# A change to a kernel

A Trainium2 kernel in raw Bass. Each change is traced through the code before it is run; then its result is given, and at the end why.

## The inputs

From the reference program:

~~~python
kernel_name = 'mk_hybrid_d1_jaxref_r4_308dd6'
~~~

The reference program's inputs, by name, type and shape:

~~~text
L0_attn_a_x: float32 [2, 1024, 512]
L0_attn_a_w_qkv: float32 [512, 8192]
L0_attn_a_w_z: float32 [512, 4096]
L0_attn_a_w_b: float32 [512, 32]
L0_attn_a_w_a: float32 [512, 32]
L0_attn_a_conv_w: float32 [4, 8192]
L0_attn_a_dt_bias: float32 [32]
L0_attn_a_A_log: float32 [32]
L0_attn_a_norm_w: float32 [128]
L0_attn_a_w_out: float32 [4096, 512]
L0_attn_b_A_log: float32 [512, 16]
L0_attn_b_x_proj_w: float32 [32, 512]
L0_attn_b_x_proj_b: float32 [32]
L0_attn_b_dt_proj_w: float32 [512, 512]
L0_attn_b_dt_proj_b: float32 [512]
L0_attn_b_out_proj_w: float32 [512, 512]
L0_attn_b_out_proj_b: float32 [512]
L0_ffn_gate_up_packed: int32 [2816, 64]
L0_ffn_gate_up_scales: float16 [4, 2816]
L0_ffn_down_packed: int32 [512, 176]
L0_ffn_down_scales: float16 [11, 512]
~~~

## The kernel

This version passes the check below. Parts that the changes do not touch are left out, as marked.

~~~python
from contextlib import ExitStack
import math
import concourse.bass as bass
from concourse import mybir
F32 = mybir.dt.float32
F16 = mybir.dt.float16
I32 = mybir.dt.int32
ALU = mybir.AluOpType
ACT = mybir.ActivationFunctionType
AX = mybir.AxisListType
P = 128
BANK = 512
B, T, D = 2, 1024, 512
KT = D // P
HK, HV, DK = 16, 32, 128
REP = HV // HK
# ... lines 17 to 21 left out
NC = T // P
NH = T // BANK
HALF = NC // 2
INNER = 1408
GU = 2 * INNER
OT, IT, HT = GU // P, INNER // P, D // P
# ... lines 28 to 33 left out
def signals(nc, ctx, names):
    return {name: ctx.enter_context(nc.semaphore(name)) for name in names.split()}
def sbuf(nc, ctx, name, shape, dt=F32):
    return ctx.enter_context(nc.sbuf_tensor(name, shape, dt))
def constants(nc, ctx):
# ... lines 39 to 44 left out
    bias = sbuf(nc, ctx, "bias_cols", [P, 4])
    on = signals(nc, ctx, "const_pool const_fold")
    cut = lambda t: t[:, :].rearrange("p (q w) -> p q w", w=BASE)
    def make(e):
        made = 0
# ... lines 50 to 53 left out
        def select(ap, pattern, op, base, mult, value):
# ... lines 55 to 57 left out
            e.affine_select(out=ap, in_=ap, pattern=pattern, compare_op=op, fill=value, base=base,
                            channel_multiplier=mult).then_inc(on["const_pool"], 1)
# ... lines 60 to 73 left out
    def fold(e):
        e.wait_ge(on["const_pool"], CONST_STEPS)
        for name, t, first, step in (("strict_even", "strict", 0, 2), ("strict_odd", "strict", 1, 2),
                                     ("base_ident", "ident", 0, 1)):
            folded = cut(c[t])[:, first::step, :].rearrange("p q w -> p w q")
            e.tensor_reduce(c[name][:, :], folded, AX.X, ALU.add).then_inc(on["const_fold"], 1)
        halves = c["block_mask"][:, :].rearrange("p (a w) -> p a w", a=2)
        e.tensor_tensor(slot_mask[:, :], halves[:, 0, :], halves[:, 1, :], ALU.add).then_inc(on["const_fold"], 1)
        odd = cut(c["block_mask"])[:, 1::2, :].rearrange("p q w -> p w q")
        e.tensor_reduce(neg_odd[:, :], odd, AX.X, ALU.add).then_inc(on["const_fold"], 1)
        e.wait_ge(on["const_fold"], 5)
        e.tensor_scalar(neg_odd[:, :], neg_odd[:, :], -1.0, None, ALU.mult).then_inc(on["const_fold"], 1)
        e.wait_ge(on["const_fold"], 6)
    def wait_folded(e):
        e.wait_ge(on["const_fold"], 6)
    c["make"], c["wait_made"], c["fold"], c["wait_folded"] = make, wait_made, fold, wait_folded
    c["slot_mask"], c["neg_odd"] = slot_mask, neg_odd
# ... lines 91 to 102 stand in the diff
K, Q, V0, V1 = range(4)
def unit_at(slot, first):
    n, k = divmod(slot - first, PER_UNIT)
    return (n if 0 <= n < UNITS else None), k
def unit_at_only(slot, offset):
    n, k = unit_at(slot, offset)
    return n if k == 0 else None
ATTENTION_SIGNALS = """
# ... lines 111 to 114 left out
    oT_pe wout_pe
    taps rate ln_a xnT softplus_a e_gc gc_rows raw tap3 silu ss_copy ln norm_exp chunk_exp decay_exp v_evict q_state k_scaled
    u_copy squares z_evict z_silu rstd_ln rstd oT_copy inv_neg invT
    stats xn gate_in softplus g_in gc gates conv col_beta decay_sub lT a_weight base inv_dve resid state o_add
    gate x_add
    pad inv_zero select k_weight mask square o_square o_factor o_scaled
"""
def attention(nc, ctx, c, banks, dram, x_in, x_out):
    on = signals(nc, ctx, ATTENTION_SIGNALS)
    with ExitStack() as st:
        sb = lambda name, shape: sbuf(nc, st, name, shape)
        x = sb("x", [P, NC, D])
        xnT = sb("xnT", [P, B, KT, T])
        six, moments, rstd = sb("six", [P, NC, 6]), sb("moments", [P, NC, 2]), sb("rstd", [P, NC])
# ... lines 129 to 131 left out
        norm_w = sb("norm_w", [P, 1])
        w_qkv = sb("w_qkv", [P, 2, KT, P])
        w_z = sb("w_z_unit", [P, 2, KT, REP * P])
        w_out = sb("w_out_unit", [P, 2, REP, D])
# ... lines 136 to 144 left out
        invT = sb("invT", [P, NC, REP, P])
# ... lines 146 to 148 left out
        off = sb("off", [P, NC, P // 2])
        o = sb("o", [P, O_RING, REP, P])
        z = sb("z", [P, NC, REP, P])
        o_rstd = sb("o_rstd", [P, 2, NC, REP])
# ... lines 153 to 159 stand in the diff
        n_gate = NC * 2 * HV
        gate = z_flat[:, 0:n_gate].rearrange("p (c h) -> p c h", c=NC)
        gate_tail = z_flat[:, n_gate:2 * n_gate].rearrange("p (c h) -> p c h", c=NC)
        g_in_flat = z_flat[:, 2 * n_gate:2 * n_gate + NC * HV]
# ... lines 164 to 173 left out
        o_half = lambda N, a: o[:, (8 * N + HALF * a) % O_RING:(8 * N + HALF * a) % O_RING + HALF, :, :]
        flat = lambda ap: ap.rearrange("p r w -> p (r w)")
        lT_i = lT[:, :, :, :].rearrange("p c r w -> p (c r) w")
        invT_i = lambda a: invT[:, HALF * a:HALF * (a + 1), :, :].rearrange("p c r w -> p (c r) w")
        first_tile = lambda g: (KEY_DIM // P + g, g, 2 * KEY_DIM // P + REP * g, 2 * KEY_DIM // P + REP * g + 1)
        PROJ, ZB, INV, MIX, KB, UB, QB, OB = banks
        inv_ps = INV[:, :].rearrange("p (n w) -> p n w", n=NC)
        pair_ps = MIX[:, :].rearrange("p (c a w) -> p c a w", c=2, a=2)
# ... lines 182 to 187 stand in the diff
        evens = inv[:, :, :].rearrange("p n (s h w) -> p n s h w", s=2, h=2)[:, :, :, 0, :]
        tile_ps = inv_ps[:, :, 0:32]
        evens_ps = tile_ps.rearrange("p n (s w) -> p n s w", s=2)
        def sync(e):
            for k in range(4):
                rows = x_in[0].rearrange("(c p) d -> p c d", p=P)[:, 2 * k:2 * k + 2, :]
                e.dma_start(x[:, 2 * k:2 * k + 2, :], rows).then_inc(on[f"x_load{k}"], 16)
# ... lines 195 to 206 left out
            e.dma_start(norm_w[:, :], dram["norm_w"].rearrange("(p o) -> p o", o=1)).then_inc(on["params"], 16)
# ... lines 208 to 210 left out
            def store_x(N, t):
                e.wait_ge(on["x_add"], 8 * N + t + 1)
                e.dma_start(x_out[N // HK][t * P:(t + 1) * P, :], x[:, t, :]).then_inc(on["x_store"], 16)
            for slot in range(ATTENTION_SLOTS + 1):
# ... lines 215 to 226 left out
                for a in range(2):
                    N = unit_at_only(slot, 3 + 4 * a)
                    if N is not None:
# ... lines 230 to 232 left out
                        rows = dram["gc"][N // HK, REP * g:REP * (g + 1), T // 2 * a:T // 2 * (a + 1)]
                        e.dma_start(decay_half(N, a).rearrange("p r c w -> p r (c w)"),
                                    rows.partition_broadcast(P)).then_inc(on[f"decay{a}{N % 2}"], 16)
# ... lines 236 to 243 left out
                if N is not None:
# ... lines 245 to 248 left out
                    e.dma_start(w_out[:, N % 2, :, :], src).then_inc(on[f"w_out{N % 2}"], 16)
# ... lines 250 to 259 left out
        def tensor(e):
            def g_pair(n, a, pair):
                N = n
                if pair == 1:
                    e.wait_ge(on["a_weight"], 4 * N + 2 * a + 1)
# ... lines 265 to 275 left out
            def sums(N):
                e.wait_ge(on["square"], 2 * N + 2)
                if N > 0:
                    e.wait_ge(on["a_weight"], 4 * N)
# ... lines 280 to 292 left out
            def turn_v(n, group):
# ... lines 294 to 296 left out
                if group == 0:
                    e.wait_ge(on["a_weight"], 4 * N + 2)
# ... lines 299 to 305 left out
            def inverse(n, a, level, part):
# ... lines 307 to 309 left out
                if level == 0 and part == 0:
                    e.wait_ge(on["mask"], H + 1)
                    if H > 0:
                        e.wait_ge(on["invT"], H)
# ... lines 314 to 373 left out
            for slot in range(ATTENTION_SLOTS):
# ... lines 375 to 432 left out
                if n_scan is not None:
# ... lines 434 to 441 left out
                    if t % HALF == 0:
                        e.wait_ge(on["invT"], 2 * N + t // HALF + 1)
                    if at > 0:
                        e.wait_ge(on["o_add"], at)
                    for r in range(REP):
                        rhs = resid[:, r, :] if t > 0 else v_tok[:, N % 2, 0, r, :]
                        made = e.matmul(two(UB, 0)[:, r, :], invT[:, t, r, :], rhs, start=True, stop=True)
                    made.then_inc(on["u_pe"], 1)
                n = unit_at_only(slot, 6)
                if n is not None:
                    sums(n)
                for p in range(2):
                    n = unit_at_only(slot, 10 + p)
                    if n is not None:
                        turn_v(n, 2 * p)
# ... lines 457 to 469 stand in the diff
                    pair, i = divmod(t, 2)
                    if t == 0:
                        e.wait_ge(on[f"w_z{N % 2}"], 16 * (N // 2 + 1))
                    if i == 0 and 4 * N + pair > 0:
                        e.wait_ge(on["z_evict"], 4 * N + pair)
# ... lines 475 to 481 left out
                for a in range(2):
                    n = unit_at_only(slot, 9 + 4 * a)
                    if n is not None:
                        g_pair(n, a, 1)
                if n_scan is not None:
# ... lines 487 to 491 left out
                    if t % HALF == 0:
                        e.wait_ge(on["a_weight"], 4 * N + 2 * (t // HALF) + 2)
                    if t < NC - 1:
                        for r in range(REP):
                            made = e.matmul(two(KB, REP * P)[:, r, :], k_scaled[:, r, :], u[:, r, :],
                                            start=True, stop=True)
                        made.then_inc(on["s_pe"], 1)
                    for r in range(REP):
                        made = e.matmul(two(UB, REP * P)[:, r, :], decay[:, s, r, t, :], u[:, r, :],
                                        start=True, stop=True)
                    made.then_inc(on["a_pe"], 1)
                inverse_step(slot, 1)
                if n_out is not None:
                    N, t = n_out, t_out
# ... lines 506 to 513 stand in the diff
                if n is not None:
                    turn_sums(n)
                for p in range(2):
                    n = unit_at_only(slot, 10 + p)
                    if n is not None:
                        turn_v(n, 2 * p + 1)
                for a in range(2):
                    n = unit_at_only(slot, 8 + 4 * a)
                    if n is not None:
                        g_pair(n, a, 0)
        def scalar(e):
            def norms(N):
                e.wait_ge(on["ss_turned"], N + 1)
                by_token = MIX[:, :].rearrange("p (i t w) -> p i t w", i=2, w=32)[:, :, :, 0]
                e.activation(ln_norm[:, N % 3, :, :], by_token, ACT.Ln, bias=c["eps"]).then_inc(on["ln"], 1)
# ... lines 529 to 531 left out
                e.activation(v_scale[:, :], ln_norm[:, N % 3, K, :], ACT.Exp, scale=0.5).then_inc(on["norm_exp"], 1)
                if N >= 3:
                    e.wait_ge(on["o_scaled"], 2 * (N - 2))
                e.activation(q_square[:, N % 3, :], ln_norm[:, N % 3, Q, :], ACT.Exp, scale=-1.0).then_inc(
                    on["norm_exp"], 1)
                e.activation(q_factor[:, N % 3, :], ln_norm[:, N % 3, Q, :], ACT.Exp, scale=-0.5,
                             bias=c["q_scale"]).then_inc(on["norm_exp"], 1)
            def evict_v(n, group):
# ... lines 540 to 544 left out
                e.wait_ge(on["norm_exp"], 3 * N + 1)
                for i in range(4):
                    t = 4 * q + i
                    made = e.activation(v_tok[:, N % 2, t, r, :], MIX[:, i * P:(i + 1) * P], ACT.Copy,
                                        scale=v_scale[:, t:t + 1])
                made.then_inc(on["v_evict"], 1)
            def silu(n, i):
# ... lines 552 to 558 left out
                e.activation(out, acc, ACT.Silu).then_inc(on["silu"], 1)
            def row_scale(b):
                e.wait_ge(on["stats"], 2 * NC * (b + 1))
                e.activation(rstd[:, :], moments[:, :, 1], ACT.Ln, bias=c["ln_eps"]).then_inc(on["ln_a"], 1)
                e.wait_ge(on["ln_a"], 2 * b + 1)
                e.activation(rstd[:, :], rstd[:, :], ACT.Exp, scale=-0.5).then_inc(on["ln_a"], 1)
            def evict_rows(b, tiles):
                for t in tiles:
                    e.wait_ge(on["xn_turned"], NC * b + t + 1)
                    e.copy(xnT[:, b, :, t * P:(t + 1) * P],
                           (QB, OB)[t % 2][:, :].rearrange("p (j w) -> p j w", w=P)).then_inc(on["xnT"], 1)
# ... lines 570 to 573 left out
            e.copy(conv_w[:, :, :].rearrange("p t n -> p (t n)"), PROJ[:, 0:2 * P]).then_inc(on["taps"], 1)
            evict_rows(0, range(NC))
            e.wait_ge(on["params"], 48)
            e.activation(decay_rate[:, :], decay_rate[:, :], ACT.Exp).then_inc(on["rate"], 1)
            for slot in range(ATTENTION_SLOTS):
# ... lines 579 to 585 left out
                for b in range(B):
                    if slot == GATES[b] + 1:
                        e.wait_ge(on["gc"], b + 1)
                        e.activation(e_gc[:, b, :, :], gc, ACT.Exp).then_inc(on["e_gc"], 1)
# ... lines 590 to 592 left out
                if n_scan is not None:
# ... lines 594 to 596 left out
                    if t > 0:
                        e.wait_ge(on["o_add"], at)
                        for r in range(REP):
                            made = e.activation(q_state[:, r, :], two(QB, 0)[:, r, :], ACT.Copy,
                                                scale=e_gc[:, N // HK, REP * (N % HK) + r, t:t + 1])
                        made.then_inc(on["q_state"], 1)
                    if t % HALF == 0:
                        e.wait_ge(on["k_weight"], 2 * N + t // HALF + 1)
                    if t < NC - 1:
                        for r in range(REP):
                            made = e.activation(k_scaled[:, r, :], QB[:, 2 * P:3 * P], ACT.Copy,
                                                scale=k_weight[:, N % 2, t, r:r + 1])
                        made.then_inc(on["k_scaled"], 1)
                for a in range(2):
                    n = unit_at_only(slot, 5 + 4 * a)
                    if n is not None:
# ... lines 613 to 616 left out
                        e.activation(chunk_decay[:, N % 2, :, HALF * a:HALF * (a + 1)],
                                     decay_half(N, a)[:, :, :, P - 1], ACT.Exp).then_inc(on["chunk_exp"], 1)
                for i in range(4):
                    n = unit_at_only(slot, 2 + 2 * i)
                    if n is not None:
# ... lines 622 to 626 left out
                        elif i == Q and n > 0:
                            e.wait_ge(on["v_turned"], 4 * N - 1)
                        elif i == V0 and n > 0:
                            e.wait_ge(on["v_turned"], 4 * N)
                        elif i == V1:
                            e.wait_ge(on["ss_turned"], N + 1)
                        if p == 0:
                            e.wait_ge(on["pad"], 1)
# ... lines 635 to 641 stand in the diff
                        silu(n_qk, K)
                        silu(n_qk, Q)
                    if n_v is not None:
                        silu(n_v, V0)
                        silu(n_v, V1)
                    if n_z is None:
                        e.preload_act_table_set(EXP_SET)
                n, k = unit_at(slot, 0)
                if n is not None:
# ... lines 651 to 656 left out
                    e.copy(raw[:, i % 2, PAD + h * BANK:PAD + (h + 1) * BANK], PROJ[:, :]).then_inc(on["raw"], 1)
                if slot in (5, 6):
                    evict_rows(1, range(4 * (slot - 5), 4 * (slot - 4)))
                for b in range(B):
# ... lines 661 to 663 left out
                    if slot == GATES[b]:
# ... lines 665 to 667 left out
                        e.activation(gate_tail, gate, ACT.Abs).then_inc(on["softplus_a"], 1)
                        e.wait_ge(on["softplus_a"], 3 * b + 1)
                        e.activation(gate_tail, gate_tail, ACT.Exp, scale=-1.0).then_inc(on["softplus_a"], 1)
                        e.wait_ge(on["softplus_a"], 3 * b + 2)
                        e.activation(gate_tail, gate_tail, ACT.Ln, bias=c["one"]).then_inc(on["softplus_a"], 1)
                if n_scan is not None:
# ... lines 674 to 681 stand in the diff
                    e.wait_ge(on["sums"], n + 1)
                    e.copy(norm_rows(n), MIX[:, :]).then_inc(on["ss_copy"], 1)
                for p in range(2):
                    n = unit_at_only(slot, 10 + p)
                    if n is not None:
                        evict_v(n, 2 * p)
                for a in range(2):
                    n = unit_at_only(slot, INVERSE + 4 * a + 2)
                    if n is not None:
                        H = 2 * n + a
                        e.wait_ge(on["inv_pe"], 6 * H + 5)
# ... lines 693 to 701 stand in the diff
                        N = n
# ... lines 703 to 717 stand in the diff
                    pair = t // 2
                    e.wait_ge(on["z_pe"], 4 * N + pair + 1)
                    if n > 0:
                        e.wait_ge(on["gate"], 2 * (N - 1) + pair // 2 + 1)
                    else:
                        e.wait_ge(on["gc_store"], 32 * B)
                    e.copy(z[:, 2 * pair:2 * pair + 2, :, :].rearrange("p i r w -> p i (r w)"),
                           ZB[:, :].rearrange("p (i w) -> p i w", i=2)).then_inc(on["z_evict"], 1)
                for a in range(2):
                    n = unit_at_only(slot, INVERSE + 4 * a + 2)
                    if n is not None:
                        N = n
                        e.wait_ge(on["inv_pe"], 6 * (2 * N + a) + 6)
                        e.copy(invT_i(a)[0:hp, :, hp:P], inv_ps[0:hp, :, :]).then_inc(on["invT"], 1)
                if n_scan is not None:
# ... lines 733 to 735 left out
                    if at > 0:
                        e.wait_ge(on["squares"], at)
                    if t == 0 and n_scan >= 2:
                        e.wait_ge(on["o_scaled"], 2 * (N - 1))
                    for r in range(REP):
                        made = e.activation(squares[:, r, :], o[:, at % O_RING, r, :], ACT.Square,
                                            accum_out=o_rstd[:, N % 2, t, r:r + 1])
                    made.then_inc(on["squares"], 1)
        def vector(e):
            def evict_pair(n, a, pair):
# ... lines 746 to 754 left out
                e.tensor_tensor(lT[:, t:t + 2, :, :], wide(K), weight, ALU.mult).then_inc(on["lT"], 1)
                e.wait_ge(on["lT"], at + 1)
                e.wait_ge(on["k_weight"], H + 1)
                e.tensor_tensor(weight, wide(Q), weight, ALU.mult).then_inc(on["a_weight"], 1)
            def base_inverse(n, a, section):
# ... lines 760 to 764 left out
                if section == 0:
# ... lines 766 to 772 left out
                    e.tensor_tensor(even, l_quads[:, :, 0:BASE], wide(c["strict_even"]), ALU.mult).then_inc(on["base"], 1)
                    e.tensor_tensor(odd, l_quads[:, :, BASE:2 * BASE], wide(c["strict_odd"]), ALU.mult).then_inc(
# ... lines 775 to 778 left out
                    e.tensor_tensor(n_base[:, :, :], even, odd, ALU.add).then_inc(on["base"], 1)
                    e.wait_ge(on["base"], step + 7)
                    e.tensor_tensor(even, even, odd, ALU.add).then_inc(on["base"], 1)
                done = step + 8
                for j in range(1, BASE - 1):
                    if section == (1 if j < 7 else 2 if j < 11 else 3):
                        lanes = [16 * (lane // 16) + j for lane in range(32)]
                        row, cols = odd[:, :, 0:j], n_base[:, :, 0:j]
                        col = even[:, :, j:j + 1].broadcast_to([P, NC, j])
# ... lines 788 to 790 left out
                        e.tensor_tensor(row, row, col, ALU.mult).then_inc(on["base"], 1)
                        e.wait_ge(on["base"], done + 2)
                        e.tensor_tensor(cols, cols, row, ALU.add).then_inc(on["base"], 1)
                    done += 3
                if section == 3:
                    e.wait_ge(on["base"], done)
                    e.tensor_tensor(n_base[:, :, :], n_base[:, :, :], wide(c["base_ident"]), ALU.add).then_inc(
# ... lines 798 to 801 left out
            def turn_inverse(a):
                for q in (slice(0, hp), slice(hp, P)):
                    e.transpose(invT_i(a)[q, :, q], inv[q, :, :]).then_inc(on["inv_dve"], 1)
            def add_x(slot):
                n, t = unit_at(slot, WOUT)
                if n is not None:
                    at = 8 * n + t
                    e.wait_ge(on["wout_pe"], at + 1)
                    if n == HK:
# ... lines 811 to 817 stand in the diff
                    e.wait_ge(on["xn"], NC * b)
                for t in range(NC):
                    if b == 0 and t % 2 == 0:
                        e.wait_ge(on[f"x_load{t // 2}"], 16)
# ... lines 822 to 827 left out
            def normed_rows(b):
                e.wait_ge(on["stats"], 2 * NC * (b + 1))
                e.wait_ge(on["ln_a"], 2 * b + 2)
                for t in range(NC):
                    e.tensor_scalar(xn(b, t), x[:, t, :] if b == 0 else xn(b, t), moments[:, t, 0:1], rstd[:, t:t + 1],
                                    ALU.subtract, ALU.mult).then_inc(on["xn"], 1)
            def gates_first(b):
# ... lines 835 to 841 left out
                e.tensor_scalar(gate[:, :, 0:HV], gate_ps[:, :, 0:HV], -1.0, None, ALU.mult).then_inc(on["gate_in"], 1)
                e.tensor_tensor(gate[:, :, HV:], gate_ps[:, :, HV:],
                                dt_bias[:, :].unsqueeze(1).broadcast_to([P, NC, HV]), ALU.add).then_inc(
# ... lines 845 to 847 left out
                e.scalar_tensor_tensor(gate, gate, 0.0, gate_tail, ALU.max, ALU.add).then_inc(on["softplus"], 1)
# ... lines 849 to 853 left out
                e.tensor_tensor(g_in, by_head(gate[:, :, HV:]),
                                decay_rate[:, :].unsqueeze(2).broadcast_to([P, HV, NC]), ALU.mult).then_inc(
                    on["g_in"], 1)
            def gates_second(b):
# ... lines 858 to 862 left out
                e.tensor_scalar(gc, sums_ps, -1.0, None, ALU.mult).then_inc(on["gc"], 1)
                e.wait_ge(on["gc"], b + 1)
                e.tensor_tensor(gc_beta[:, b, :, :], gc, by_head(gate[:, :, 0:HV]), ALU.add).then_inc(on["gates"], 1)
                e.wait_ge(on["e_gc"], b + 1)
                e.tensor_scalar(neg_e_gc[:, b, :, :], e_gc[:, b, :, :], -1.0, None, ALU.mult).then_inc(on["gates"], 1)
# ... lines 868 to 870 left out
            for slot in range(ATTENTION_SLOTS):
# ... lines 872 to 882 left out
                if n_scan is not None and t_scan > 0:
# ... lines 884 to 887 left out
                    if t in (1, HALF):
                        e.wait_ge(on["v_evict"], 4 * N + 2 * (t // HALF) + 2)
# ... lines 890 to 899 left out
                for a in range(2):
                    n = unit_at_only(slot, 9 + 4 * a)
                    if n is not None:
                        evict_pair(n, a, 0)
                for a in range(2):
                    n = unit_at_only(slot, 8 + a)
                    if n is not None:
                        N = n
                        if a == 0:
# ... lines 909 to 913 left out
                            norm = ln_norm[:, N % 3, K, :].unsqueeze(1).broadcast_to([P, REP, NC])
                            heads = slice(REP * (n % HK), REP * (n % HK + 1))
                            e.tensor_tensor(col_beta[:, :, :], gc_beta[:, n // HK, heads, :], norm, ALU.add).then_inc(
                                on["col_beta"], 1)
                        e.wait_ge(on["chunk_exp"], 2 * N + a + 1)
                        e.wait_ge(on["col_beta"], N + 1)
                        dec = decay_half(N, a)
# ... lines 921 to 930 stand in the diff
                for i in range(4):
                    n = unit_at_only(slot, 2 + 2 * i)
                    if n is not None:
                        N = n
# ... lines 935 to 938 left out
                        for k, tap in enumerate(range(PAD - 1, -1, -1)):
                            if k > 0:
                                e.wait_ge(on["conv"], 3 * p + k)
                            e.scalar_tensor_tensor(acc, raw[:, i % 2, tap:tap + T], conv_w[:, tap, col:col + 1], acc,
                                                   ALU.mult, ALU.add).then_inc(on["conv"], 1)
                for a in range(2):
                    n = unit_at_only(slot, 11 + 4 * a)
                    if n is not None:
                        base_inverse(n, a, 1)
                for a in range(2):
                    for level in range(2):
                        n = unit_at_only(slot, INVERSE + 4 * a + level)
                        if n is not None:
# ... lines 952 to 955 left out
                            e.tensor_scalar(off[:, :, 0:32], tile_ps, sign, None, ALU.mult).then_inc(on["inv_dve"], 1)
# ... lines 957 to 960 left out
                if n_scan is not None:
                    N, t = n_scan, t_scan
                    at = 8 * N + t
                    if t == 0:
                        e.wait_ge(on["s_pe"], LINKS * N + 1)
                        e.tensor_copy(state[:, :, :], two(KB, REP * P)).then_inc(on["state"], 1)
                    elif t < NC - 1:
                        e.wait_ge(on["s_pe"], LINKS * N + t + 1)
                        if t in (1, HALF):
                            e.wait_ge(on["chunk_exp"], 2 * N + t // HALF + 1)
# ... lines 971 to 977 left out
                    if at >= O_RING:
                        e.wait_ge(on["oT_pe"], at - O_RING + 1)
                    if t == 0:
                        e.tensor_copy(o[:, at % O_RING, :, :], two(UB, REP * P)).then_inc(on["o_add"], 1)
                    else:
                        e.wait_ge(on["q_state"], LINKS * N + t)
                        e.tensor_tensor(o[:, at % O_RING, :, :], two(UB, REP * P), q_state[:, :, :], ALU.add).then_inc(
                            on["o_add"], 1)
                for a in range(2):
                    for level in range(2):
                        n = unit_at_only(slot, INVERSE + 4 * a + level)
                        if n is not None:
# ... lines 990 to 992 left out
                            if level == 0:
                                e.tensor_tensor(evens, evens_ps, evens, ALU.add).then_inc(on["inv_dve"], 1)
                                e.wait_ge(on["inv_dve"], INV_STEPS * H + 3)
                                if n >= 1:
                                    e.wait_ge(on["u_pe"], 8 * (n - 1) + HALF * a + HALF)
# ... lines 998 to 1003 left out
                    n = unit_at_only(slot, 10 + 4 * a)
                    if n is not None:
                        base_inverse(n, a, 0)
                    n = unit_at_only(slot, 11 + 4 * a)
                    if n is not None:
                        base_inverse(n, a, 2)
                    n = unit_at_only(slot, 12 + 4 * a)
                    if n is not None:
                        base_inverse(n, a, 3)
            add_x(ATTENTION_SLOTS - 1)
        def gpsimd(e):
            c["make"](e)
# ... lines 1016 to 1029 stand in the diff
                        N = n
                        e.wait_ge(on["decay_sub"], 2 * N + a + 1)
                        dec = decay_half(N, a)
                        e.affine_select(out=dec, in_=dec, pattern=[[0, REP], [0, HALF], [1, P]], compare_op=ALU.is_ge,
                                        fill=NO_WEIGHT, base=0, channel_multiplier=-1).then_inc(on["select"], 1)
                    n = unit_at_only(slot, 12 + 4 * a)
                    if n is not None:
# ... lines 1037 to 1043 left out
                        block = n_base[:, :, :].unsqueeze(2).broadcast_to([P, NC, 4, BASE])
                        keep = c["slot_mask"][:, :].rearrange("p (q w) -> p q w", w=BASE).unsqueeze(1).broadcast_to(
                            [P, NC, 4, BASE])
                        e.tensor_tensor(blocks, block, keep, ALU.mult).then_inc(on["mask"], 1)
                    n = unit_at_only(slot, (8, 11)[a])
                    if n is not None:
                        N = n
                        e.wait_ge(on["decay_exp"], 2 * N + a + 1)
                        if n >= 2:
                            e.wait_ge(on["k_scaled"], LINKS * (N - 2) + HALF * a + HALF - a)
                        e.tensor_copy(k_weight[:, N % 2, HALF * a:HALF * (a + 1), :],
                                      decay_half(N, a)[:, :, :, P - 1].rearrange("p r c -> p c r")).then_inc(
                            on["k_weight"], 1)
                n = unit_at_only(slot, 5)
                if n is not None:
                    N = n
                    for p in range(2):
# ... lines 1061 to 1078 stand in the diff
            block.vector(vector)
            block.scalar(scalar)
            block.gpsimd(gpsimd)
BLOCKS = B * NH
FLOAT_BITS = -0x7E400000
HALF_POWER = 2.0 ** 63
TILES = BANK // P
# ... lines 1086 to 1089 left out
PIECES = [("up", i, half) for i in range(IT) for half in range(2)] + [("down", k, 0) for k in range(len(DOWN_PIECES))]
# ... lines 1091 to 1098 left out
        at = stage_start(q)
# ... lines 1100 to 1108 left out
        at = RUN_START[R]
# ... lines 1110 to 1121 left out
def second_half(nc, ctx, c, banks, dram, x_in, x_out):
    on = signals(nc, ctx, SECOND_SIGNALS)
    with ExitStack() as st:
        sb = lambda name, shape, dt=F32: sbuf(nc, st, name, shape, dt)
# ... lines 1126 to 1128 left out
        six, moments, rstd = sb("six_f", [P, TILES, 6]), sb("moments_f", [P, TILES, 2]), sb("rstd_f", [P, TILES])
        gate, hidden = sb("gate", [P, BANK]), sb("hidden", [P, 2, BANK])
        squares, rms = sb("squares_f", [P, D]), sb("rms", [P, TILES])
# ... lines 1132 to 1134 left out
        GB, UB, DB, WB, YB = banks[0], banks[1], banks[2:6], banks[6], banks[7]
# ... lines 1136 to 1161 left out
        def silu_gate(e, R, i):
# ... lines 1163 to 1167 left out
            e.activation(gate[:, :], GB[:, :], ACT.Silu).then_inc(on["gate_silu"], 1)
            e.preload_act_table_set(EXP_SET)
        def make_hidden(e, R, i):
# ... lines 1171 to 1175 left out
            e.tensor_tensor(hidden[:, U % 2, :], UB[:, :], gate[:, :], ALU.mult).then_inc(on["hidden"], 1)
        def square_down(e, R):
# ... lines 1178 to 1180 left out
            for t in range(TILES):
                if R > 0 or t > 0:
                    e.wait_ge(on["down_square"], TILES * R + t)
                e.activation(squares[:, :], DB[t][:, :], ACT.Square, accum_out=rms[:, t:t + 1]).then_inc(
                    on["down_square"], 1)
            e.wait_ge(on["down_square"], TILES * (R + 1))
            e.activation(rms[:, :], rms[:, :], ACT.Ln, bias=c["eps"], scale=1.0 / D).then_inc(on["rms_ln"], 1)
            e.wait_ge(on["rms_ln"], 2 * R + 1)
            e.activation(rms[:, :], rms[:, :], ACT.Exp, scale=-0.5).then_inc(on["rms_ln"], 1)
        def add_residual(e, R):
# ... lines 1191 to 1194 left out
            for t in range(TILES):
                row = x[:, q, t, :]
                e.scalar_tensor_tensor(row, DB[t][:, :], rms[:, t:t + 1], row, ALU.mult, ALU.add).then_inc(
# ... lines 1198 to 1212 left out
        def ffn_rstd(e, R):
            e.wait_ge(on["ffn_stats"], 2 * TILES * (R + 1))
            e.activation(rstd[:, :], moments[:, :, 1], ACT.Ln, bias=c["ln_eps"]).then_inc(on["ffn_ln"], 1)
            e.wait_ge(on["ffn_ln"], 2 * R + 1)
            e.activation(rstd[:, :], rstd[:, :], ACT.Exp, scale=-0.5).then_inc(on["ffn_ln"], 1)
        def ffn_normed(e, R, t):
# ... lines 1219 to 1221 left out
            e.tensor_scalar(xn[:, t % 2, :], x[:, q, t, :], moments[:, t, 0:1], rstd[:, t:t + 1],
                            ALU.subtract, ALU.mult).then_inc(on["ffn_xn"], 1)
# ... lines 1224 to 1233 left out
        def beside(i, place):
            ahead = [("piece", k) for k in pieces_before(i + 1)] if i + 1 < IT else []
# ... lines 1236 to 1242 left out
        with ExitStack() as head:
            hb = lambda name, shape, dt=F32: sbuf(nc, head, name, shape, dt)
            words_gu, words_down = hb("words_gu", [P, OT, D // NIB], I32), hb("words_down", [P, HT, INNER // NIB], I32)
            rows16, rows32, scale = hb("rows16", [P, 2, P], F16), hb("rows32", [P, 2, P]), hb("scale", [P, 2, P])
# ... lines 1247 to 1251 left out
            def piece(k):
                kind, i, half = PIECES[k]
# ... lines 1254 to 1342 left out
            def scalar(e):
# ... lines 1344 to 1369 left out
                for i in range(IT):
# ... lines 1371 to 1373 left out
                    if i == 2:
                        e.wait_ge(on["ss_params"], 48)
                        e.activation(rate[:, :, :], rate[:, :, :], ACT.Exp).then_inc(on["rate_exp"], 1)
# ... lines 1377 to 1383 left out
            def vector(e):
                def unpack(k):
                    words, ng, by, _ = piece(k)
# ... lines 1387 to 1547 left out
        def scalar(e):
# ... lines 1549 to 1591 left out
            for slot in range(SLOTS):
# ... lines 1593 to 1603 left out
                if at is not None:
# ... lines 1605 to 1609 left out
                    e.activation(step_decay[:, (p + 2) % 4, :], dt[:, (KT * q + i) % 2, :], ACT.Exp,
                                 scale=rate[:, i, n:n + 1]).then_inc(on["step_decay"], 1)
# ... lines 1612 to 1740 left out
def program(nc, a, out):
    with ExitStack() as ctx:
        c = constants(nc, ctx)
        banks = [ctx.enter_context(nc.psum_tensor(f"bank{i}", [P, BANK], F32)) for i in range(8)]
        dram = dict(a)
        dram["gc"] = nc.dram_tensor("gc_rows", [B, HV, T], F32, kind="Internal").ap()
        dram["bc"] = nc.dram_tensor("bc_rows", [B, 2 * NS, T], F32, kind="Internal").ap()
# ... lines 1748 to 1775 left out
~~~

## The check

Each version is built for the chip and then run in the instruction-level simulator with its race detector on. The run must end, and the outputs must be finite and agree with the reference within bounds. A version can fail by a data race, a semaphore race, a deadlock, NaN or inf, wrong values, a read of memory that it has not written, or a refusal by the build. The simulator fills memory that was never written with NaN and refuses most reads of bytes that still belong to an earlier tile.

## Change 1, to the kernel above

~~~diff
--- before.py
+++ after.py
@@ -91,12 +91,12 @@
     c["eps"], c["ln_eps"], c["q_scale"], c["one"] = (bias[:, i:i + 1] for i in range(4))
     return c
 PER_UNIT = NC
-INVERSE, SCAN, ZPROJ, WOUT = 13, 16, 17, 27
+INVERSE, SCAN, ZPROJ, WOUT = 13, 16, 17, 23
 LAST = WOUT + NC
 UNITS = B * HK
 ATTENTION_SLOTS = PER_UNIT * (UNITS - 1) + LAST
 GATES = (0, 9)
-O_RING = 12
+O_RING = 8
 LINKS = NC - 1
 BASE_STEPS = 4 + 4 + 3 * (BASE - 2) + 1
 INV_STEPS = 9
@@ -153,7 +153,7 @@
         ln_norm, q_square, q_factor = sb("ln_norm", [P, 3, 2, NC]), sb("q_square", [P, 3, NC]), sb("q_factor", [P, 3, NC])
         v_scale, col_beta = sb("v_scale", [P, NC]), sb("col_beta", [P, REP, NC])
         squares = sb("squares", [P, REP, P])
-        oT = sb("oT", [P, REP, P])
+        oT = sb("oT", [P, 2, REP, P])
         state, resid, u, q_state = (sb(name, [P, REP, P]) for name in ("state", "resid", "u", "q_state"))
         k_scaled = sb("k_scaled", [P, REP, P])
         z_flat = z[:, :, :, :].rearrange("p c r w -> p (c r w)")
@@ -182,6 +182,14 @@
         two = lambda bank, lo: bank[:, lo:lo + REP * P].rearrange("p (r w) -> p r w", r=REP)
         by_head = lambda ap: ap.rearrange("p c h -> p h c")
         hp = P // 2
+        def turned_o(N, t):
+            return two(OB, 0) if N < UNITS - 1 else two(PROJ, t % 2 * REP * P)
+        def out_rows(N, t):
+            return OB if N < UNITS - 1 or t % 2 == 0 else INV
+        def turned_in(N, t):
+            if N < UNITS - 1:
+                return (t,)
+            return {1: (1, 2), 2: (3,), 3: (), 4: (4, 5), 5: (6,), 6: (7,), 7: ()}.get(t, (t,))
         def decay_half(N, a):
             return decay[:, N % 2, :, HALF * a:HALF * (a + 1), :]
         norm_rows = lambda N: conv[:, (4 * N + K) % 3, 0:BANK]
@@ -457,13 +465,18 @@
                 n_out, t_out = unit_at(slot, WOUT)
                 if n_out is not None:
                     N, t = n_out, t_out
-                    if t % HALF == 0:
-                        e.wait_ge(on["gate"], 2 * N + t // HALF + 1)
-                    if 8 * N + t > 0:
-                        e.wait_ge(on["x_add"], 8 * N + t)
-                    for r in range(REP):
-                        made = e.transpose(two(OB, 0)[:, r, :], o[:, (8 * N + t) % O_RING, r, :], c["ident"][:, :])
-                    made.then_inc(on["oT_pe"], 1)
+                    for ahead in turned_in(N, t):
+                        at = 8 * N + ahead
+                        if ahead % HALF == 0:
+                            e.wait_ge(on["gate"], 2 * N + ahead // HALF + 1)
+                        if N < UNITS - 1:
+                            if at > 0:
+                                e.wait_ge(on["x_add"], at)
+                        elif ahead >= 2:
+                            e.wait_ge(on["oT_copy"], at - 1)
+                        for r in range(REP):
+                            made = e.transpose(turned_o(N, ahead)[:, r, :], o[:, at % O_RING, r, :], c["ident"][:, :])
+                        made.then_inc(on["oT_pe"], 1)
                 n, t = unit_at(slot, ZPROJ)
                 if n is not None:
                     N = n
@@ -506,8 +519,12 @@
                     if t == 0:
                         e.wait_ge(on[f"w_out{N % 2}"], 16 * (N // 2 + 1))
                     e.wait_ge(on["oT_copy"], 8 * N + t + 1)
+                    if N == UNITS - 1:
+                        e.wait_ge(on["x_add"], 8 * N + max(t - 1, 0))
+                        if t == 1:
+                            e.wait_ge(on["invT"], 2 * UNITS)
                     for r in range(REP):
-                        made = e.matmul(OB[:, :], oT[:, r, :], w_out[:, N % 2, r, :],
+                        made = e.matmul(out_rows(N, t)[:, :], oT[:, t % 2, r, :], w_out[:, N % 2, r, :],
                                         start=r == 0, stop=r == REP - 1)
                     made.then_inc(on["wout_pe"], 1)
                 n = unit_at_only(slot, 6)
@@ -635,7 +652,10 @@
                         col = first_tile(n % HK)[i]
                         e.activation(conv[:, p % 3, :], raw[:, i % 2, PAD:PAD + T], ACT.Copy,
                                      scale=conv_w[:, PAD, col:col + 1]).then_inc(on["tap3"], 1)
-                n_qk, n_v, n_z = unit_at_only(slot, 5), unit_at_only(slot, 9), unit_at_only(slot, 25)
+                n_qk, n_v = unit_at_only(slot, 5), unit_at_only(slot, 9)
+                n_z, a_z = unit_at_only(slot, 21), 0
+                if n_z is None:
+                    n_z, a_z = unit_at_only(slot, 25), 1
                 if n_qk is not None or n_v is not None or n_z is not None:
                     e.preload_act_table_set(SILU_SET)
                     if n_qk is not None:
@@ -674,8 +694,9 @@
                     e.wait_ge(on["u_pe"], 8 * (n_scan) + t_scan + 1)
                     e.copy(u[:, :, :], two(UB, 0)).then_inc(on["u_copy"], 1)
                 if n_z is not None:
-                    e.wait_ge(on["z_evict"], 4 * n_z + 4)
-                    e.activation(z[:, :, :, :], z[:, :, :, :], ACT.Silu).then_inc(on["z_silu"], 1)
+                    e.wait_ge(on["z_evict"], 4 * n_z + 2 * a_z + 2)
+                    z_half = z[:, HALF * a_z:HALF * (a_z + 1), :, :]
+                    e.activation(z_half, z_half, ACT.Silu).then_inc(on["z_silu"], 1)
                     e.preload_act_table_set(EXP_SET)
                 n = unit_at_only(slot, 6)
                 if n is not None:
@@ -693,9 +714,10 @@
                         e.mul(off[hp:P, :, :], inv_ps[hp:P, :, :], -1.0).then_inc(on["inv_neg"], 1)
                 n, t = unit_at(slot, WOUT)
                 if n is not None:
-                    e.wait_ge(on["oT_pe"], 8 * n + t + 1)
-                    e.activation(oT[:, :, :], two(OB, 0), ACT.Copy, scale=norm_w[:, 0:1]).then_inc(
-                        on["oT_copy"], 1)
+                    for ahead in turned_in(n, t):
+                        e.wait_ge(on["oT_pe"], 8 * n + ahead + 1)
+                        e.activation(oT[:, ahead % 2, :, :], turned_o(n, ahead), ACT.Copy, scale=norm_w[:, 0:1]).then_inc(
+                            on["oT_copy"], 1)
                 for a in range(2):
                     n = unit_at_only(slot, (8, 11)[a])
                     if n is not None:
@@ -703,15 +725,16 @@
                         e.wait_ge(on["select"], 2 * N + a + 1)
                         dec = decay_half(N, a)
                         e.activation(dec, dec, ACT.Exp).then_inc(on["decay_exp"], 1)
-                n = unit_at_only(slot, 24)
-                if n is not None:
-                    N = n
-                    e.wait_ge(on["o_square"], N + 1)
-                    square_sum = o_rstd[:, N % 2, :, :]
-                    e.activation(square_sum, square_sum, ACT.Ln, bias=c["eps"], scale=1.0 / DK ** 2).then_inc(
-                        on["rstd_ln"], 1)
-                    e.wait_ge(on["rstd_ln"], N + 1)
-                    e.activation(square_sum, square_sum, ACT.Exp, scale=-0.5).then_inc(on["rstd"], 1)
+                for a in range(2):
+                    n = unit_at_only(slot, 20 + 4 * a)
+                    if n is not None:
+                        N = n
+                        e.wait_ge(on["o_square"], 2 * N + a + 1)
+                        square_sum = o_rstd[:, N % 2, HALF * a:HALF * (a + 1), :]
+                        e.activation(square_sum, square_sum, ACT.Ln, bias=c["eps"], scale=1.0 / DK ** 2).then_inc(
+                            on["rstd_ln"], 1)
+                        e.wait_ge(on["rstd_ln"], 2 * N + a + 1)
+                        e.activation(square_sum, square_sum, ACT.Exp, scale=-0.5).then_inc(on["rstd"], 1)
                 n, t = unit_at(slot, ZPROJ)
                 if n is not None and t % 2 == 1:
                     N = n
@@ -811,7 +834,7 @@
                         e.wait_ge(on["x_again"], 16 * (t + 1))
                     elif n > 0:
                         e.wait_ge(on["x_add"], at - 7)
-                    e.tensor_tensor(x[:, t, :], OB[:, :], x[:, t, :], ALU.add).then_inc(on["x_add"], 1)
+                    e.tensor_tensor(x[:, t, :], out_rows(n, t)[:, :], x[:, t, :], ALU.add).then_inc(on["x_add"], 1)
             def row_stats(b):
                 if b > 0:
                     e.wait_ge(on["stats"], 2 * NC * b)
@@ -921,10 +944,10 @@
                         col = col_beta[:, :, HALF * a:HALF * (a + 1)].unsqueeze(3).broadcast_to([P, REP, HALF, P])
                         e.tensor_tensor(dec, dec, col, ALU.subtract).then_inc(on["decay_sub"], 1)
                 for a in range(2):
-                    n = unit_at_only(slot, 26 + a)
+                    n = unit_at_only(slot, 22 + 4 * a)
                     if n is not None:
                         N = n
-                        e.wait_ge(on["z_silu"], N + 1)
+                        e.wait_ge(on["z_silu"], 2 * N + a + 1)
                         e.wait_ge(on["o_scaled"], 2 * N + a + 1)
                         rows = o_half(N, a)
                         e.tensor_tensor(rows, rows, z[:, HALF * a:HALF * (a + 1), :, :], ALU.mult).then_inc(on["gate"], 1)
@@ -1016,14 +1039,27 @@
             e.memset(raw[:, :, 0:PAD], 0.0).then_inc(on["pad"], 1)
             e.memset(invT[:, :, :, 0:hp].rearrange("p c r w -> p (c r) w"), 0.0).then_inc(on["inv_zero"], 1)
             for slot in range(ATTENTION_SLOTS):
-                n = unit_at_only(slot, 24)
-                if n is not None:
-                    N = n
-                    e.wait_ge(on["squares"], 8 * N + 8)
-                    e.wait_ge(on["norm_exp"], 3 * N + 3)
-                    by = q_square[:, N % 3, :].unsqueeze(2).broadcast_to([P, NC, REP])
-                    e.tensor_tensor(o_rstd[:, N % 2, :, :], o_rstd[:, N % 2, :, :], by, ALU.mult).then_inc(
-                        on["o_square"], 1)
+                for a in range(2):
+                    half = slice(HALF * a, HALF * (a + 1))
+                    n = unit_at_only(slot, 20 + 4 * a)
+                    if n is not None:
+                        N = n
+                        e.wait_ge(on["squares"], 8 * N + HALF * a + HALF)
+                        e.wait_ge(on["norm_exp"], 3 * N + 3)
+                        by = q_square[:, N % 3, half].unsqueeze(2).broadcast_to([P, HALF, REP])
+                        e.tensor_tensor(o_rstd[:, N % 2, half, :], o_rstd[:, N % 2, half, :], by, ALU.mult).then_inc(
+                            on["o_square"], 1)
+                    n = unit_at_only(slot, 21 + 4 * a)
+                    if n is not None:
+                        N = n
+                        e.wait_ge(on["rstd"], 2 * N + a + 1)
+                        by = q_factor[:, N % 3, half].unsqueeze(2).broadcast_to([P, HALF, REP])
+                        e.tensor_tensor(o_rstd[:, N % 2, half, :], o_rstd[:, N % 2, half, :], by, ALU.mult).then_inc(
+                            on["o_factor"], 1)
+                        e.wait_ge(on["o_factor"], 2 * N + a + 1)
+                        rows = o_half(N, a)
+                        by = o_rstd[:, N % 2, half, :].unsqueeze(3).broadcast_to([P, HALF, REP, P])
+                        e.tensor_tensor(rows, rows, by, ALU.mult).then_inc(on["o_scaled"], 1)
                 for a in range(2):
                     n = unit_at_only(slot, 8 + a)
                     if n is not None:
@@ -1061,18 +1097,6 @@
                         e.wait_ge(on["silu"], 4 * N + p + 1)
                         vec = kq[:, N % 3, p, :]
                         e.tensor_tensor(conv[:, (4 * N + p) % 3, :], vec, vec, ALU.mult).then_inc(on["square"], 1)
-                n = unit_at_only(slot, 25)
-                if n is not None:
-                    N = n
-                    e.wait_ge(on["rstd"], N + 1)
-                    by = q_factor[:, N % 3, :].unsqueeze(2).broadcast_to([P, NC, REP])
-                    e.tensor_tensor(o_rstd[:, N % 2, :, :], o_rstd[:, N % 2, :, :], by, ALU.mult).then_inc(
-                        on["o_factor"], 1)
-                    e.wait_ge(on["o_factor"], N + 1)
-                    for a in range(2):
-                        rows = o_half(N, a)
-                        by = o_rstd[:, N % 2, HALF * a:HALF * (a + 1), :].unsqueeze(3).broadcast_to([P, HALF, REP, P])
-                        e.tensor_tensor(rows, rows, by, ALU.mult).then_inc(on["o_scaled"], 1)
         with nc.Block() as block:
             block.sync(sync)
             block.tensor(tensor)
~~~

### Trace

1. The hunks in diff order:
- `WOUT` 27→23 and `O_RING` 12→8.
- `oT` gains a two-deep dimension.
- `turned_o`, `out_rows` and `turned_in` are added; the last unit (N=31) is turned in PROJ, its products alternate OB and INV, and transposes run ahead.
- Tensor: the transpose loop with waits on `x_add` or `oT_copy`; the output product with waits on `x_add` and `invT`.
- Scalar: `z_silu`, `oT_copy`, `rstd_ln` and `rstd` run per half.
- Vector: `add_x` reads `out_rows`; `gate` moves to offsets 22 and 26.
- Gpsimd: `o_square`, `o_factor` and `o_scaled` run per half at 20/24 and 21/25; the old blocks at 24 and 25 go.

2. Slots. `LAST` = 31, so `ATTENTION_SLOTS` = 8·31+31 = 279. For unit 31 the last transpose/product slot is 248+30 = 278, which is inside the range. Unit N scans at 8N+16..23.

3. Half-0 chain. `squares` reaches 8N+4 in scalar slot 8N+19. Gpsimd at +20 waits `squares >= 8N+4`, then increments `o_square` to 2N+1. Scalar at +20 waits for that and raises `rstd` to 2N+1. Gpsimd at +21 waits for `rstd`, makes `o_factor` 2N+1, then `o_scaled` 2N+1. Scalar at +21 waits `z_evict >= 4N+2`, whose pairs come at +18 and +20. Vector at +22 gates, and tensor at +23 waits `gate >= 2N+1`. Half 1 follows at +24, +25, +26, with tensor at +27 waiting 2N+2. The events come in order 20, 24, 28 (next unit), so the counts 2N+a+1 match the order of increments. No cycle shows here.

4. Removed waits. The old block at 24 held waits on `squares` and `norm_exp`; both return in the new loop. `q_square` and `q_factor` slot N%3 is rewritten after `o_scaled >= 2*(N-2)`, which covers unit N-3. `o_rstd[:, N % 2]` is rewritten after `o_scaled >= 2*(N-1)`, which covers unit N-2. These still count two per unit.

5. z. Offsets 21 and 25 are 5 and 1 modulo 8, so `n_z, a_z` never needs both. The eviction of pair p waits `gate >= 2*(N-1)+p//2+1`: pair 0 at 8N+18 needs the gate at 8N+14, and pair 2 at 8N+22 needs the gate at 8N+18. Each half is free when rewritten.

6. Ring of 8. Does `o_add` overwrite a live tile? For at ≥ 8 it waits `oT_pe >= at-7`, which is tile t of unit N-1, transposed at 8N+15+t. The scan of tile t is at 8N+16+t. The tensor transpose needs gates made at vector offsets 22 and 26, before the scans that reuse each half. `o_half` starts at 0 or 4 and never crosses 8. Closed for both data and progress.

7. `oT`, last unit. Transpose 2 is issued at t=1, after product 0 on the same queue. The Trainium skill's TensorE page states that matmuls complete in program order. Scalar writes `oT[:, 0]` for tile 2 only after `oT_pe >= 8n+3`, so product 0 has read it. Tile 3 follows product 1. Tiles 4 and 5 at t=4 follow products 2 and 3; tiles 6 and 7 at t=5 and 6 follow 4 and 5. Closed.

8. Output banks, last unit. Product t waits `x_add >= 8N+max(t-1,0)`. t=0: OB, 248, all of unit 30 added. t=1: INV, 248, while vector may read OB, a different bank. t=2: OB, 249, tile 0 added. t=7: INV, 254, tile 5 added. The t=1 wait `invT >= 64` covers the final scalar read of INV. `out_rows` gives vector the same bank.

9. PROJ on entry. The last `raw` copy of PROJ precedes the V1 convolution and silu of unit 31, hence its v, scan and gate. Transpose 0 waits `gate >= 63`. Ordered through that chain.

10. PROJ inside the last unit. `turned_o` returns `two(PROJ, t % 2 * REP * P)`: even tiles use columns 0..255 and odd tiles 256..511. A row of 512 fp32 is 2 KiB, so both halves are one bank, across all four quadrants. At t=0, product 0 waits `oT_copy >= 249`, so copy 0 is done. At t=1, `turned_in` gives (1, 2). Transpose 1 writes columns 256..511 and raises `oT_pe` to 250. Scalar then passes `oT_pe >= 8n+ahead+1` = 250 and reads those columns. Tensor goes to ahead=2, at=250, and waits `oT_copy >= at - 1` = 249, already met by copy 0. It writes columns 0..255 of PROJ. Is anything ordering transpose 2 against copy 1? Copy 1 raises `oT_copy` to 250, which tensor awaits only before product 1, later in the slot. Nothing does. The bytes are disjoint, but the bank and quadrants are the same.

11. The PSUM page of the Trainium skill says a TensorE write and a ScalarE read on one bank and quadrant at the same time raise a collision even at disjoint columns, and can give wrong reads. The existing kernel guards UB this way: `u_pe` into the low half waits `o_add >= at`, although `o_add` reads the high half.

12. The same gap recurs. At t=2, transpose 3 waits `oT_copy >= 250` (copies 0 and 1) while copy 2 may still read PROJ. At t=4, transpose 5 waits 252 (copies 0..3) while copy 4 may read. At t=5, transpose 6 waits 253 and copy 5 may be open. The wait counts bytes of a half, not the bank.

13. Progress there. Transpose 4 waits `gate >= 64` from vector slot 274, before tensor slot 275; the `oT_copy` waits refer to earlier copies. No hang shows. The slots of the w_out loads and stores are among left-out lines, as is the place of `add_x` within a slot; nothing printed faults them.

14. Weighing. The half-unit pipeline, ring, `oT` and OB/INV alternation close. The one open pair is the write of transpose 2 against the scalar read of tile 1 in PROJ, both released by transpose 1, so overlap is likely rather than remote. No value fault or hang comes before it. The forecast is a PSUM bank conflict; the remaining doubt is whether the detector judges disjoint halves by bank.

Verdict before the run: it fails with a data race (chance of passing: 34 in 100).

### Result

The version failed with a data race.

~~~text
PsumBankConflict: PSUM bank conflict (core 0): Activation READ(bank0) and the earlier PE WRITE(bank0) both use PSUM bank 0, partitions 0-31, and nothing orders them: the earlier instruction is PE instruction #14412 and engine Activation is only synchronized with PE instructions through #14410.
Prior Instruction I-18783 :  PE Matmult out=[dt.float32@bank0_set+128:[[512, 128], [1, 128]]] in=[dt.float32@ident_set:[[128, 128], [1, 128]], dt.float32@o_set+640:[[2048, 128], [1, 128]]] start_tensor_calc=True stop_tensor_calc=True is_transpose=True tile_size=(128, 128) tile_position=(0, 0)  update:S[oT_pe]++1
Current Instruction I-39469 : ACT Activation wait:S[oT_pe]>=250 out=[dt.float32@oT_set+256:[[512, 128], [1, 256]]] in=[dt.float32@bank0_set+256:[[512, 128], [1, 256]], 0, dt.float32@norm_w_set:[[1, 128], [1, 1]], 0] func=ActivationFunctionType.Copy  update:S[oT_copy]++1
~~~

## Trying a fix

Steps 10 to 12 found this. Transpose 2, PE #14412, writes `bank0_set+128`; copy 1, waiting `oT_pe` at 250, reads `bank0_set+256` and knows PE only through #14410. The repair makes each such transpose await every earlier copy, also for tiles 3, 5 and 6.

~~~diff
--- before.py
+++ after.py
@@ -474,5 +474,5 @@
                                 e.wait_ge(on["x_add"], at)
                         elif ahead >= 2:
-                            e.wait_ge(on["oT_copy"], at - 1)
+                            e.wait_ge(on["oT_copy"], at)
                         for r in range(REP):
                             made = e.transpose(turned_o(N, ahead)[:, r, :], o[:, at % O_RING, r, :], c["ident"][:, :])
~~~

Before transpose `ahead`, a wait for `at` counts copies 0 to `ahead - 1`, so no scalar read of PROJ stays open. In the pairs (1, 2) and (4, 5), the first transpose increments `oT_pe` before the second waits, and its copy needs only that increment, so no cycle forms. Copies precede the z eviction in a slot, and the last scan is over by t=1. The remaining risk is a fault hidden behind this one in left-out lines, such as the stores or the order of `add_x`. Chance of passing: 87 in 100.

The patched version passed the check.

The run confirms the cure in the simulator; the patched version was not run on a chip. The order added is one way to meet the rule for a shared bank. It gives up the overlap of a transpose with the preceding tile's copy, and keeps transposing ahead of the products. The one line also mends tile 7, which the cause leaves out: its old wait was met with copy 6 open.

## Why change 1 failed

The rule is the one that step 11 takes from the PSUM page: two engines need an order by bank and quadrant, even at disjoint columns. Before the change each transpose waited for `x_add` of the preceding tile. That add follows the tile's product, which had waited for its `oT_copy`, so the copy had ended.

A chip would be harmed if the accesses overlap: PSUM_COLLISION and wrong reads. No chip run was made.

The trace in hindsight. The forecast was right. Step 10 decided it, and the message names its pair. Steps 11 and 12 supplied the bank rule and the later gaps at transposes 3, 5 and 6. Transpose 7 has the same gap (it waits 254 with copy 6 open). The patched version closes them all with one wait.

One item of step 1 is false: `oT_copy` runs once per tile, in the `turned_in` loop, not per half; no later step rests on it. Step 14's "The one open pair" is too narrow, since step 12 had already listed more. The closing doubt of step 14, whether disjoint halves are judged by bank, is settled by the message. Step 13's remark on loads and stores, and part of step 9's chain for PROJ, rested on left-out lines; the pass of the patched version speaks for them in the simulator only.

To carry over. When a PSUM ping-pong is made from two halves of one bank and the producer runs one tile ahead, check that each TensorE write is ordered, one way or the other and directly or through a chain, against every read by another engine of the same bank and quadrant, not just against reads of its own half.
